# A change to a kernel

A Trainium2 kernel in Tile for eight cores. Each change is traced through the code before it is run; then its result is given, and at the end why.

## The inputs

From the reference program:

~~~python
kernel_name = 'mk_xattn_ffn_d1_seqx_r4_db638b'
~~~

The reference program's inputs, by name, type and shape, before any split over the cores:

~~~text
x: bfloat16 [16, 256, 256]
ctx_1024: bfloat16 [16, 256, 256]
L0_xattn_igate_kernel: bfloat16 [768, 8]
L0_xattn_igate_bias: bfloat16 [8]
L0_xattn_fgate_kernel: bfloat16 [768, 8]
L0_xattn_fgate_bias: bfloat16 [8]
L0_xattn_outnorm_weight: bfloat16 [8, 32]
L0_ffn_w12: bfloat16 [8, 1024, 256]
L0_ffn_w3: bfloat16 [8, 256, 512]
L0_ffn_gate_w: bfloat16 [8, 256]
~~~

## The kernel

This version passes the check below. Parts that the changes do not touch are left out, as marked.

~~~python
import math
from contextlib import ExitStack
import concourse.bass as bass
import concourse.tile as tile
from concourse import mybir
from concourse.libnrt import PhysicalAddress, get_dma_mask_from_physical, logical_to_physical_core_id
BF = mybir.dt.bfloat16
F32 = mybir.dt.float32
U32 = mybir.dt.uint32
I32 = mybir.dt.int32
ALU = mybir.AluOpType
ACT = mybir.ActivationFunctionType
AX = mybir.AxisListType
ENG = mybir.EngineType
GROUPS = [list(range(8))]
MESH = ("core_a", "core_b", "hbm")
C = 64
def input_shard_spec():
    return {
        "x": (MESH, None, None),
        "ctx_1024": (MESH, None, None),
        "L0_ffn_w12": (MESH, None, None),
        "L0_ffn_w3": (MESH, None, None),
    }
WEIGHT = {
# ... lines 26 to 266 left out
class Plan:
    LAT = {"P": 0.2, "A": 0.13, "D": 0.13, "G": 0.15}
    def __init__(self, banks, free):
        self.banks = {k: [0.0] * n for k, n in banks.items()}
        self.free = dict(free)
        self.ops, self.tiles, self.hints, self.boost = {}, {}, [], {}
    def op(self, name, eng, fn, deps=(), acq=(), uses=(), at=0.0, tail=0.0, every=False):
        assert name not in self.ops, name
        for tag, tile in acq:
            self.tiles[tile] = dict(tag=tag, users=set())
            uses = (*uses, tile)
        self.ops[name] = dict(eng=eng, fn=fn, deps=list(deps), acq=acq, uses=uses, at=at, tail=tail, every=every)
    def run(self):
        ops = self.ops
        for n, o in ops.items():
            for u in o["uses"]:
                self.tiles[u]["users"].add(n)
        succ = {n: [] for n in ops}
        for n, o in ops.items():
            for d in o["deps"]:
                succ[d].append(n)
        for a, b in self.hints:
            succ[a].append(b)
        memo = {}
        def path(n):
            if n not in memo:
                memo[n] = ops[n]["tail"] + min(ops[n]["eng"].values()) + 0.13 + max((path(m) for m in succ[n]), default=0.0)
            return memo[n]
        for n in ops:
            path(n)
        for n in ops:
            memo[n] += self.boost.get(n, 0.0)
        end, eng_of, todo = {}, {}, list(ops)
        while todo:
            cand = []
            for n in todo:
                o = ops[n]
                if any(d not in end for d in o["deps"]):
                    continue
                t = o["at"]
                t = max([t] + [min(self.banks[tag]) for tag, _ in o["acq"]])
                if t == math.inf:
                    continue
                best = None
                if o["every"]:
                    st = max([t, max(self.free.values()) - 1.0] + [end[d] for d in o["deps"]])
                    best = (st, "D", min(o["eng"].values()))
                for e, dur in () if o["every"] else o["eng"].items():
                    last = [end_ + 0.15 for u in o["uses"] for e_, end_ in self.tiles[u].get("last", {}).items() if e_ != e]
                    st = max([t, *last, self.free[e]] + [end[d] + (self.LAT[eng_of[d]] if eng_of[d] != e else 0.1 * (e != "P")) for d in o["deps"]])
                    if best is None or st + dur < best[0] + best[2]:
                        best = (st, e, dur)
                cand.append((best, n))
            assert cand, todo
            t0 = min(c[0][0] for c in cand)
            (st, e, dur), n = max((c for c in cand if c[0][0] <= t0 + 0.1), key=lambda c: memo[c[1]])
            for (s2, e2, d2), m in cand:
                if e2 == e and memo[m] > memo[n] and s2 < st + 0.5 * dur:
                    (st, e, dur), n = (s2, e2, d2), m
            o = ops[n]
            for tag, tile in o["acq"]:
                slots = self.banks[tag]
                k = slots.index(min(slots))
                slots[k] = math.inf
                self.tiles[tile]["slot"] = k
            if e == "P":
                self.idle(st - self.free[e])
            o["fn"](e, 0.0)
            self.free[e] = end[n] = st + dur
            if o["every"]:
                for k in self.free:
                    self.free[k] = max(self.free[k] + dur, st)
            eng_of[n] = e
            todo.remove(n)
            for u in o["uses"]:
                x = self.tiles[u]
                x["users"].discard(n)
                x.setdefault("last", {})[e] = st + dur
                x["end"] = max(x.get("end", 0.0), st + dur)
                if not x["users"]:
                    self.banks[x["tag"]][x["slot"]] = x["end"] + 0.1
def kernel(tc, ins, outs):
    nc = tc.nc
    V, S, G, T = nc.vector, nc.scalar, nc.gpsimd, nc.tensor
    out = outs[0]
    x, ctx = ins["x"], ins["ctx_1024"]
    pre = "L0_xattn_"
    HL = 0.5 * math.log(32.0)
    with (
        tc.sbuf_pool(name="const", bufs=1) as cp,
        tc.sbuf_pool(name="work", bufs=2) as wp,
        tc.psum_pool(name="psA", bufs=2) as psA,
        tc.psum_pool(name="psB", bufs=2) as psB,
        tc.psum_pool(name="psH", bufs=1) as psH,
        tc.psum_pool(name="psM", bufs=1) as psM,
        ExitStack() as stack,
    ):
        x_sb = cp.tile([128, 4, 256], BF, name="x_sb")
        c_sb = cp.tile([128, 4, 256], BF, name="c_sb")
        wraw = cp.tile([128, 2, 6, 8], BF, name="wraw")
        w12_sb = cp.tile([128, 8, 256], BF, name="w12_sb")
        w3_sb = cp.tile([128, 2, 512], BF, name="w3_sb")
        braw = cp.tile([48, 1], BF, name="braw")
        ow_sb = cp.tile([128, 256], BF, name="ow_sb")
        gw_sb = cp.tile([8, 256], BF, name="gw_sb")
        xv = x[:, :, :].rearrange("b (s p) d -> p b s d", p=128)
        for b in range(2):
            nc.sync.dma_start(out=x_sb[:, 2 * b : 2 * b + 2], in_=xv[:, b])
        nc.scalar.dma_start(out=c_sb[:], in_=ctx[:, :, :].rearrange("b (s p) d -> p (b s) d", p=128))
        nc.sync.dma_start(out=wraw[:, 0], in_=ins[pre + "fgate_kernel"][:, :].rearrange("(k p) n -> p k n", p=128))
        nc.sync.dma_start(out=wraw[:, 1], in_=ins[pre + "igate_kernel"][:, :].rearrange("(k p) n -> p k n", p=128))
        nc.sync.dma_start(out=w12_sb[:], in_=ins["L0_ffn_w12"][0, :, :].rearrange("(j p) d -> p j d", p=128))
        nc.sync.dma_start(out=w3_sb[:], in_=ins["L0_ffn_w3"][0, :, :].rearrange("(j p) d -> p j d", p=128))
        stack.enter_context(tc.manual_schedule(engines={ENG.DVE, ENG.PE, ENG.Activation, ENG.Pool}))
        S.preload_act_table_set("natural_log_exp_and_others")
        G.memset(braw[:], 0.0)
        for b in range(2):
            for r0, nm in ((0, "fgate_bias"), (32, "igate_bias")):
                nc.sync.dma_start(
                    out=braw[r0 + 8 * b : r0 + 8 * b + 8, 0:1], in_=ins[pre + nm][:].rearrange("(n o) -> n o", o=1)
                )
        nc.sync.dma_start(out=gw_sb[:], in_=ins["L0_ffn_gate_w"][:, :])
        nc.sync.dma_start(
            out=ow_sb[:], in_=ins[pre + "outnorm_weight"][:, :].rearrange("h d -> (h d)").partition_broadcast(128)
        )
        dif = cp.tile([128, 128], F32, name="dif")
        iotaC = cp.tile([128, C], BF, name="iotaC")
        iota8 = cp.tile([128, 2, 8], F32, name="iota8")
        d16 = cp.tile([128, 16], F32, name="d16")
        ident = cp.tile([128, 128], BF, name="ident")
        identf = cp.tile([128, 128], F32, name="identf")
        neg = cp.tile([128, 4, 128], BF, name="neg")
        tri = cp.tile([128, 128], BF, name="tri")
        cen = cp.tile([128, 128], BF, name="cen")
        bm = cp.tile([128, 4], F32, name="bm")
        zero = cp.tile([128, 1], F32, name="zero")
        ones = cp.tile([128, 1], BF, name="ones")
        most = cp.tile([1, 2], I32, name="most")
        over = cp.tile([1, 1], I32, name="over")
        sel16 = cp.tile([128, 16], F32, name="sel16")
        sel = cp.tile([128, 16, 128], BF, name="sel")
        m2 = cp.tile([128, 256], BF, name="m2")
        wz = cp.tile([128, 2, 6, 48], BF, name="wz")
        bias = cp.tile([48, 1], F32, name="bias")
        v1 = cp.tile([128, 4, 8, 33], BF, name="v1")
        cTm = [cp.tile([128, 4, 2, 256], BF, name=f"cTm{b}") for b in range(2)]
        sb_ = [cp.tile([128, 2, 4, 33], BF, name=f"sb{b}") for b in range(2)]
        st6 = cp.tile([128, 4, 6], F32, name="st6")
        mv = cp.tile([128, 4, 2], F32, name="mv")
        lnv = cp.tile([128, 4], F32, name="lnv")
        rs = cp.tile([128, 4], F32, name="rs")
        q_sb = cp.tile([128, 4, 256], BF, name="q_sb")
        cT = [cp.tile([128, 2, 256], BF, name=f"cT{b}") for b in range(2)]
        qT = [cp.tile([128, 2, 256], BF, name=f"qT{b}") for b in range(2)]
        wT = [cp.tile([128, 1024], BF, name=f"wT{k}") for k in range(3)]
        wall = [cp.tile([128, 8, 1024], BF, name=f"wall{k}") for k in range(3)]
        af = cp.tile([16, 256], F32, name="af")
        mf = cp.tile([16, 256], F32, name="mf")
        ef = cp.tile([16, 256], F32, name="ef")
        lf = cp.tile([16, 256], F32, name="lf")
        cs = cp.tile([16, 256], F32, name="cs")
        av = cp.tile([16, 256], F32, name="av")
        mm = cp.tile([16, 256], F32, name="mm")
        rr = cp.tile([16, 4, 128], F32, name="rr")
        ig = cp.tile([16, 128], F32, name="ig")
        aT = cp.tile([128, 2, 16], F32, name="aT")
        wf = cp.tile([128, 4, 16], F32, name="wf")
        gsum = cp.tile([8, 1], F32, name="gsum")
        gwc = cp.tile([8, 256], F32, name="gwc")
        gwT = cp.tile([128, 2, 8], F32, name="gwT")
        o_sb = [cp.tile([128, 2, 256], BF, name=f"o_sb{b}") for b in range(2)]
        oall = [cp.tile([128, 8, 512], BF, name=f"oall{b}") for b in range(2)]
        cc = stack.enter_context(
            tc.collective(replica_groups=GROUPS, shared_outs=[w[:] for w in wall] + [o[:] for o in oall], sems=5)
        )
        def send_weights(k):
            inc = cc.remote_dma_broadcast_einops(wall[k][:], wT[k][:], remote_sem=cc.sems[k], repeat="R p f -> S p R f")
            cc.wait_inc(cc.sems[k], inc, acquire=[wall[k][:]])
        def transp(ps, src, b):
            for dt in range(2):
                for st in range(2):
                    T.transpose(ps[:, dt, 128 * st : 128 * st + 128], src[:, 2 * b + st, 128 * dt : 128 * dt + 128], ident[:])
        def masked_keys(t):
            for b in range(2):
                for k in range(4):
                    rows, cols = slice(32 * k, 32 * k + 32), slice(128 * t, 128 * t + 128)
                    G.tensor_copy(cTm[b][rows, k, :, cols], cT[b][rows, :, cols])
        wm = psM.tile([128, 512], F32, name="rt")[:, 0:128]
        def warm(n):
            for _ in range(int(n)):
                T.matmul(wm, ident[:], ident[:], start=True, stop=True, skip_group_check=True)
        G.iota(dif[:], [[1, 128]], base=0, channel_multiplier=-1, allow_small_or_imprecise_dtypes=True)
        G.iota(d16[:], [[1, 16]], base=0, channel_multiplier=-1, allow_small_or_imprecise_dtypes=True)
        G.memset(zero[:], 0.0)
        G.memset(ones[:], 1.0)
        G.memset(wz[:], 0.0)
        G.memset(cen[:], 0.0)
        G.memset(bm[:], 0.0)
        for k in range(4):
            G.memset(cen[32 * k : 32 * k + 32, 32 * k : 32 * k + 32], -1.0 / 32.0)
            G.memset(bm[32 * k : 32 * k + 32, k : k + 1], 1.0)
        G.memset(v1[:, :, :, 32:33], 1.0)
        for b in range(2):
            for g in range(2):
                c0 = 32 * g + 8 * b
                G.tensor_copy(wz[:, b, :, c0 : c0 + 8], wraw[:, g])
        G.memset(m2[:], 0.0)
        G.memset(cTm[0][:], 0.0)
        G.memset(cTm[1][:], 0.0)
        V.tensor_scalar(ident[:], dif[:], 0.0, None, ALU.is_equal)
        warm(24)
        V.tensor_scalar(sel16[:], d16[:], 0.0, None, ALU.is_equal)
        V.scalar_tensor_tensor(sel16[:], d16[:], -32.0, sel16[:], ALU.is_equal, ALU.add)
        V.tensor_scalar(identf[:], dif[:], 0.0, None, ALU.is_equal)
        V.tensor_scalar(tri[:], dif[:], 0.0, None, ALU.is_gt)
        for i in range(4):
            V.bn_stats(st6[:, i], x_sb[:, i])
        for i in range(4):
            V.bn_aggr(mv[:, i], st6[:, i])
        S.mul(sel[:], sel16[:].unsqueeze(2).to_broadcast([128, 16, 128]), -1.0)
        S.activation(lnv[:], mv[:, :, 1], ACT.Ln, bias=1e-5)
        S.activation(rs[:], lnv[:], ACT.Exp, scale=-0.5)
        V.tensor_tensor(cen[:], cen[:], ident[:], ALU.add)
        pc = [psA.tile([128, 2, 256], BF, name="pm") for _ in range(2)]
        for b in range(2):
            transp(pc[b], c_sb, b)
        for b in range(2):
            S.copy(cT[b][:], pc[b][:])
        warm(12)
        for i in range(4):
            V.tensor_scalar(q_sb[:, i], x_sb[:, i], mv[:, i, 0:1], rs[:, i : i + 1], ALU.subtract, ALU.mult)
        gp = psM.tile([48, 256], F32, name="yp")
        pq_ = [psB.tile([128, 2, 256], BF, name="pq") for _ in range(2)]
        for b in range(2):
            transp(pq_[b], q_sb, b)
            for k in range(2, 6):
                T.matmul(gp[:], wz[:, b, k], cT[b][:, k % 2], start=(b == 0 and k == 2), stop=False)
        n = 8
        H0 = psH.tile([128, 512], F32, name="H0")
        vp = [H0[:].rearrange("p (i c) -> p i c", i=2), psH.tile([128, 2, 256], F32, name="H1")[:]]
        S.copy(qT[0][:], pq_[0][:])
        V.tensor_copy(qT[1][:], pq_[1][:])
        pw = [psA.tile([128, 1024], BF, name="pm") for _ in range(2)]
        for j in range(8):
            T.transpose(pw[0][:, 128 * j : 128 * j + 128], w12_sb[:, j, 0:128], ident[:])
        for b in range(2):
            for k in range(2):
                T.matmul(gp[:], wz[:, b, k], qT[b][:, k], start=False, stop=(n == 11))
                n += 1
        for j in range(8):
            T.transpose(pw[1][:, 128 * j : 128 * j + 128], w12_sb[:, j, 128:256], ident[:])
        halves = [slice(0, 128), slice(128, 256)]
        V.tensor_copy(bias[:], braw[:])
        V.tensor_reduce(gsum[:], gw_sb[:], AX.X, ALU.add)
        V.scalar_tensor_tensor(gwc[:], gsum[:].to_broadcast([8, 256]), -1.0 / 256.0, gw_sb[:], ALU.mult, ALU.add)
        V.tensor_copy(wT[0][:], pw[0][:])
        V.tensor_scalar(mf[:], gp[0:16], bias[0:16], 0.0, ALU.add, ALU.min)
        V.tensor_scalar(neg[:], dif[:].unsqueeze(1).to_broadcast([128, 4, 128]), 0.0, -1e30, ALU.is_lt, ALU.mult)
        for c in halves:
            S.activation(af[:, c], gp[0:16, c], ACT.Abs, bias=bias[0:16])
            S.activation(ef[:, c], af[:, c], ACT.Exp, scale=-1.0)
            S.activation(lf[:, c], ef[:, c], ACT.Ln, bias=1.0)
        S.activation(ig[:], gp[32:48, 128:256], ACT.Identity, bias=bias[32:48])
        for i in range(4):
            for dt in range(2):
                T.matmul(
                    vp[i // 2][:, i % 2, 128 * dt : 128 * dt + 128],
                    cT[i // 2][:, dt, 128 * (i % 2) : 128 * (i % 2) + 128],
                    cen[:], start=True, stop=True,
                )
        pw2 = psM.tile([128, 1024], BF, name="rt")
        for ht in range(4):
            for j in range(2):
                T.transpose(pw2[:, 256 * ht + 128 * j : 256 * ht + 128 * j + 128], w3_sb[:, j, 128 * ht : 128 * ht + 128], ident[:])
        wm = psA.tile([128, 512], F32, name="pm")[:, 0:128]
        warm(14)
        masked_keys(0)
        send_weights(0)
        masked_keys(1)
        def forget(c):
            first = cs[:, 127:128] if c.start else 0.0
            V.tensor_tensor_scan(cs[:, c], mf[:, c], lf[:, c], first, ALU.add, ALU.subtract)
            if c.start:
                V.tensor_tensor(av[:, c], ig[:], cs[:, c], ALU.subtract)
            else:
                V.scalar_tensor_tensor(av[:, c], gp[32:48, c], bias[32:48], cs[:, c], ALU.add, ALU.subtract)
        def largest(c):
            V.tensor_tensor_scan(mm[:, c], av[:, c], av[:, c], mm[:, 127:128] if c.start else -3.0e38, ALU.max, ALU.max)
        def m2_rows(c):
            V.tensor_copy(m2[0:16, c], mm[:, c])
            V.tensor_tensor(m2[32:48, c], mm[:, c], m2[0:16, c], ALU.subtract)
        forget(halves[0])
        largest(halves[0])
        m2_rows(halves[0])
        for j in range(2):
            S.copy(v1[:, 2 * j : 2 * j + 2, :, 0:32], vp[j].rearrange("p i (h d) -> p i h d", h=8))
        S.copy(wT[1][:], pw[1][:])
        S.copy(wT[2][:], pw2[:])
        send_weights(1)
        send_weights(2)
        for b in range(2):
            G.memset(sb_[b][:], 0.0)
        G.iota(iotaC[:], [[1, C]], base=-256, channel_multiplier=0, allow_small_or_imprecise_dtypes=True)
        G.iota(iota8[:, 0], [[1, 8]], base=0, channel_multiplier=0, allow_small_or_imprecise_dtypes=True)
        G.iota(
            iota8[:, 1].rearrange("p (a j) -> p a j", j=2), [[2, 4], [-1, 2]], base=1, channel_multiplier=0,
            allow_small_or_imprecise_dtypes=True,
        )
        tps = psM.tile([128, 128], F32, name="yp")
        gps = tps[:, 96:112].rearrange("p (a e) -> p a e", a=2)
        tps = tps[:, 0:96].rearrange("p (a e) -> p a e", a=6)
        for dt in range(2):
            T.transpose(gps[:, dt], gwc[:, 128 * dt : 128 * dt + 128], identf[0:8, 0:8])
        T.transpose(tps[:, 0], av[:, 0:128], identf[0:16, 0:16])
        warm(13)
        V.tensor_scalar(aT[:, 0], tps[:, 0], -HL, None, ALU.add)
        V.tensor_copy(gwT[:], gps)
        forget(halves[1])
        largest(halves[1])
        m2_rows(halves[1])
        x1 = cp.tile([128, 4, 256], F32, name="x1")
        xln = cp.tile([128, 4, 256], BF, name="xln")
        names = set()
        def sb(name, shape, dt=F32):
            return cp.tile(shape, dt, name=name)
        def tt(e, *args):
            {"D": V, "G": G}[e].tensor_tensor(*args)
        def copy(e, o_, i_):
            V.tensor_copy(o_, i_) if e == "D" else S.copy(o_, i_)
        plan = Plan(
            banks={"pm": 2, "pq": 2, "H0": 1, "H1": 1, "rt": 1, "yp": 1, "hid": 4, "sl": 4},
            free={"P": 12.64, "A": 13.1, "D": 14.15, "G": 14.1},
        )
        op = plan.op
        ps = {}
        pools = {"pm": psA, "pq": psB, "H0": psH, "H1": psH, "rt": psM, "yp": psM}
        def opens(tag, key, shape, dt=F32):
            if tag == "H0":
                ps[key] = H0[:, 0:264].rearrange("p (h d) -> p h d", h=8) if len(shape) == 3 and shape[1] == 8 else H0[:].rearrange("p (i c) -> p i c", i=2)
                return ps[key]
            ps[key] = pools[tag].tile(shape, dt, name=tag)
            return ps[key]
        def idle(t):
            tag = next((k for k in ("yp", "rt") if plan.banks[k][0] <= plan.free["P"]), None)
            if t > 0.14 and tag and "0.h03" not in ps:
                w = psM.tile([128, 512], F32, name=tag)
                for _ in range(max(1, int(0.8 * t / 0.0667))):
                    T.matmul(w[:, 0:128], ident[:], ident[:], start=True, stop=True, skip_group_check=True)
        plan.idle = idle
        ps["tps"] = tps
        M0 = mm[:, 127:128]
        plan.tiles["tps"] = dict(tag="yp", users=set(), slot=0)
        plan.banks["yp"][0] = math.inf
        def rr_(e, idle):
            V.tensor_scalar(rr[:, 0], av[:, 0:128], M0, HL, ALU.subtract, ALU.subtract)
            V.tensor_scalar(rr[:, 1], mm[:, 128:256], -1.0, M0, ALU.mult, ALU.add)
            V.scalar_tensor_tensor(rr[:, 2:4].rearrange("p a c -> p (a c)"), mm[:], -1.0, cs[:], ALU.mult, ALU.subtract)
        def rrT(e, idle):
            for st in range(4):
                T.transpose(tps[:, 2 + st], rr[:, st], identf[0:16, 0:16])
        op("avT", {"P": 0.05}, lambda e, i: T.transpose(tps[:, 1], av[:, 128:256], identf[0:16, 0:16]), uses=["tps"], at=13.8)
        op("aT1", {"D": 0.08}, lambda e, i: V.tensor_scalar(aT[:, 1], tps[:, 1], -HL, None, ALU.add), ["avT"], uses=["tps"])
        op("rr", {"D": 0.74}, rr_)
        op("rrT", {"P": 0.15}, rrT, ["rr"], uses=["tps"])
        op("wf", {"A": 0.1}, lambda e, i: S.activation(wf[:], tps[:, 2:6], ACT.Exp), ["rrT"], uses=["tps"])
        op("wfm", {"D": 0.09}, lambda e, i: V.tensor_scalar(wf[:, 2:4], wf[:, 2:4], 4e12, None, ALU.min), ["wf"])
        def attention(z):
            q = f"{z}."
            sl = slice(128 * z, 128 * z + 128)
            D = [sb(f"{q}D{g}", [128, 4, 128], BF) for g in range(4)]
            Cm = [sb(f"{q}Cm{g}", [128, 4, 128], BF) for g in range(4)]
            def state(u):
                w = f"{q}{u}"
                hd = slice(8 * u, 8 * u + 8)
                v1s = sb(w + "v1s", [128, 8, 33], BF)
                hs = sb(w + "hs", [128, 8, 33], BF)
                op(
                    w + "st1", {"D": 0.34, "G": 0.6},
                    lambda e, i: tt(e, v1s[:], v1[:, 2 * u], wf[:, 0, hd].unsqueeze(2).to_broadcast([128, 8, 33]), ALU.mult), ["wf"],
                )
                def sp(e, idle):
                    t = opens("yp", w + "sp", [128, 2, 4, 33])
                    for dt in range(2):
                        T.matmul(t[:, dt], c_sb[:, 2 * u, 128 * dt : 128 * dt + 128], v1s[:, 4 * dt : 4 * dt + 4], start=True, stop=True)
                op(w + "sp", {"P": 0.14}, sp, [w + "st1"], acq=[("yp", w + "sp")])
                def sbm(e, idle):
                    if e == "D":
                        V.tensor_tensor(
                            sb_[u][:], ps[w + "sp"][:], bm[:].unsqueeze(1).unsqueeze(3).to_broadcast([128, 2, 4, 33]), ALU.mult
                        )
                        return
                    for k in range(4):
                        S.copy(sb_[u][32 * k : 32 * k + 32, :, k], ps[w + "sp"][32 * k : 32 * k + 32, :, k])
                op(w + "sbm", {"D": 0.34, "A": 0.44}, sbm, [w + "sp"], uses=[w + "sp"])
                def hp(e, idle):
                    t = opens("yp", w + "hp", [128, 8, 33])
                    for dt in range(2):
                        T.matmul(t[:, 4 * dt : 4 * dt + 4], qT[u][:, dt, 128:256], sb_[u][:, dt], start=True, stop=True)
                op(w + "hp", {"P": 0.14}, hp, [w + "sbm"], acq=[("yp", w + "hp")])
                op(
                    w + "hs", {"D": 0.34},
                    lambda e, i: V.tensor_tensor(
                        hs[:], ps[w + "hp"][:], wf[:, 1, hd].unsqueeze(2).to_broadcast([128, 8, 33]), ALU.mult
                    ),
                    [w + "hp"], uses=[w + "hp"],
                )
                op(
                    w + "st4", {"P": 0.14},
                    lambda e, i: T.matmul(ps[f"{q}H{u}"][:, :, 0:33], ident[:], hs[:], start=False, stop=True, skip_group_check=True),
                    [w + "hs", f"{q}pv{2 * u + 1}"], uses=[f"{q}H{u}"],
                )
            for g in range(4):
                u, k = g // 2, g % 2
                def pm(e, idle, g=g, u=u, k=k):
                    p = opens("pm", f"{q}pm{g}", [128, 4, 128])
                    for j in range(4):
                        T.matmul(p[:, j], sel[:, 8 * u + 4 * k + j], m2[:, sl], start=(j == 0), stop=False, skip_group_check=True)
                    T.matmul(p[:], ident[:], neg[:], start=False, stop=True, skip_group_check=True)
                def pq(e, idle, g=g, u=u, k=k):
                    p = opens("pq", f"{q}pq{g}", [128, 4, 128])
                    for j in range(4):
                        T.matmul(p[:, j], cTm[u][:, j, k, sl], qT[u][:, k, sl], start=True, stop=True)
                def ex(e, idle, js, g=g, u=u, k=k):
                    for j in js:
                        bh = 8 * u + 4 * k + j
                        S.activation(D[g][:, j], ps[f"{q}pm{g}"][:, j], ACT.Exp, bias=aT[:, z, bh : bh + 1])
                def pv(e, idle, g=g, u=u, k=k):
                    if k == 0:
                        opens(f"H{u}", f"{q}H{u}", [128, 8, 33])
                    for j in range(4):
                        h = 4 * k + j
                        T.matmul(
                            ps[f"{q}H{u}"][:, h, 0:33], Cm[g][:, j], v1[:, 2 * u + z, h],
                            start=(h == 0), stop=(z == 0), skip_group_check=True,
                        )
                op(f"{q}pm{g}", {"P": 0.53}, pm, at=14.35 * z, acq=[("pm", f"{q}pm{g}")])
                op(f"{q}pq{g}", {"P": 0.26}, pq, acq=[("pq", f"{q}pq{g}")])
                if z == 0:
                    op(f"{q}ex{g}", {"A": 1.0}, lambda e, i, ex=ex: ex(e, i, range(4)), [f"{q}pm{g}"], uses=[f"{q}pm{g}"])
                else:
                  op(f"{q}ey{g}", {"A": 0.5}, lambda e, i, ex=ex: ex(e, i, (0, 1)), [f"{q}pm{g}", "aT1"], uses=[f"{q}pm{g}"])
                  op(f"{q}ex{g}", {"A": 0.5}, lambda e, i, ex=ex: ex(e, i, (2, 3)), [f"{q}ey{g}"], uses=[f"{q}pm{g}"])
                op(
                    f"{q}Cm{g}", {"D": 0.6}, lambda e, i, g=g: V.tensor_tensor(Cm[g][:], D[g][:], ps[f"{q}pq{g}"][:], ALU.mult),
                    [f"{q}ex{g}", f"{q}pq{g}"], uses=[f"{q}pq{g}"],
                )
                if k == 0:
                    op(f"{q}pv{g}", {"P": 0.12}, pv, [f"{q}Cm{g}"], acq=[(f"H{u}", f"{q}H{u}")])
                else:
                    op(f"{q}pv{g}", {"P": 0.12}, pv, [f"{q}Cm{g}", f"{q}pv{g - 1}"], uses=[f"{q}H{u}"])
            if z:
# ... lines 718 to 720 left out
            for t in range(2):
# ... lines 722 to 727 left out
                t_ = sb(r + "t", [128, 256])
                done = f"{q}{t}st4" if z else f"{q}pv{2 * t + 1}"
                def n1(e, idle, n=n, hk=hk, hd=hd):
                    V.scalar_tensor_tensor(n[:], ps[hk][:, :, 32], -1.0, wf[:, 2 + z, hd], ALU.mult, ALU.max)
# ... lines 732 to 740 left out
                op(r + "n2", {"D": 0.08}, lambda e, i, n=n, hk=hk: V.tensor_tensor(n[:], n[:], ps[hk][:, :, 32], ALU.max), [r + "n1"], uses=[hk])
                op(r + "n3", {"D": 0.07}, lambda e, i, n=n: V.tensor_scalar(n[:], n[:], 1e-6, 1e-3, ALU.add, ALU.mult), [r + "n2"])
                op(r + "n4", {"D": 0.08}, lambda e, i, n=n: V.tensor_tensor(n[:], n[:], n[:], ALU.mult), [r + "n3"])
                op(r + "red", {"D": 0.34}, lambda e, i, ssq=ssq, sq=sq: V.tensor_reduce(ssq[:], sq[:], AX.X, ALU.add), [r + "sq"])
                op(
                    r + "vr", {"D": 0.08},
                    lambda e, i, vr=vr, ssq=ssq, n=n: V.scalar_tensor_tensor(vr, ssq[:], 1.0 / 32.0, n[:], ALU.mult, ALU.add),
                    [r + "red", r + "n4"],
                )
# ... lines 750 to 754 left out
                op(
                    r + "t", {"D": 0.34} if z == 0 else {"D": 0.34, "G": 0.6},
                    lambda e, i, t_=t_, hw=hw, rh=rh: tt(
                        e, t_[:].rearrange("p (h d) -> p h d", h=8), hw[:], rh.unsqueeze(2).to_broadcast([128, 8, 32]), ALU.mult
                    ),
                    [r + "rh" if z == 0 else q + "rh", r + "hw"],
                )
                op(
                    r + "x1", {"D": 0.34, "G": 0.6},
                    lambda e, idle, t_=t_, i=i: tt(e, x1[:, i], t_[:], x_sb[:, i], ALU.add), [r + "t"],
                )
        def rsqrt(name, y, v, shape, deps):
            t = sb(name + "_t", shape)
            yi = y[:].bitcast(I32)
            steps = [
                lambda e, i: V.tensor_scalar(yi, v[:].bitcast(I32), 1, None, ALU.logical_shift_right),
                lambda e, i: V.tensor_scalar(yi, yi, -1.0, float(0x5F3759DF), ALU.mult, ALU.add),
            ] + 2 * [
                lambda e, i: V.tensor_tensor(t[:], y[:], y[:], ALU.mult),
                lambda e, i: V.scalar_tensor_tensor(t[:], t[:], -0.5, v[:], ALU.mult, ALU.mult),
                lambda e, i: V.scalar_tensor_tensor(y[:], t[:], 1.5, y[:], ALU.add, ALU.mult),
            ]
            for k, fn in enumerate(steps):
                last = k == len(steps) - 1
                op(name if last else f"{name}_{k}", {"D": 0.08}, fn, deps)
                deps = [f"{name}_{k}"]
        GTAG = ("pq", "pq")
        YTAG = (("yp", "H1"), ("yp", "rt"))
        def router(b):
# ... lines 784 to 793 left out
            GT = sb(q + "GT", [128, 2, 4, 128], BF)
            for t in range(2):
                r, i = f"{q}{t}.", 2 * t + b
                def xps(e, idle, t=t, i=i):
                    if t == 0:
                        opens("rt", q + "rt", [128, 2, 256])
                    p = ps[q + "rt"]
                    for dt in range(2):
                        T.transpose(p[:, t, 128 * dt : 128 * dt + 128], x1[:, i, 128 * dt : 128 * dt + 128], identf[:])
                def stats(e, idle, t=t, i=i):
                    S.activation(junk[:], x1[:, i], ACT.Copy, scale=1.0 / 256.0, accum_out=mv2[:, t, 0:1])
                    S.activation(junk[:], x1[:, i], ACT.Square, scale=1.0 / 16.0, accum_out=mv2[:, t, 1:2])
                if t == 0:
                    op(r + "xps", {"P": 0.3}, xps, [r + "x1"], acq=[("rt", q + "rt")])
                else:
                    op(r + "xps", {"P": 0.3}, xps, [r + "x1", q + "0.xps"], uses=[q + "rt"])
                op(
                    r + "xT", {"A": 0.26, "D": 0.33},
                    lambda e, i, t=t: copy(e, xT[:, t].rearrange("p a c -> p (a c)"), ps[q + "rt"][:, t]), [r + "xps"], uses=[q + "rt"],
                )
                op(r + "stats", {"A": 0.83}, stats, [r + "x1"])
            def var(e, idle):
                V.tensor_tensor(ve[:], mv2[:, :, 0], mv2[:, :, 0], ALU.mult)
                V.tensor_tensor(ve[:], mv2[:, :, 1], ve[:], ALU.subtract)
                V.tensor_scalar(ve[:], ve[:], 0.0, 1e-5, ALU.max, ALU.add)
            op(q + "var", {"D": 0.36}, var, [q + "0.stats", q + "1.stats"])
            sc = lambda: ps[q + "rt"][:, 0, 0:32].rearrange("p (a e) -> p a e", a=4)
            def sps(e, idle):
                p = sc()
                for t in range(2):
                    for dt in range(2):
                        T.matmul(p[:, t], xT[:, t, dt], gwT[:, dt], start=(dt == 0), stop=(dt == 1), skip_group_check=True)
            def mxix(e, idle):
                for t in range(2):
                    V.max(mx[:, t], sc()[:, t])
                for t in range(2):
                    V.max_index(ix[:, t], mx[:, t], sc()[:, t])
            op(q + "sps", {"P": 0.93}, sps, [q + "0.xT", q + "1.xT"], uses=[q + "rt"])
            op(q + "mxix", {"D": 0.35}, mxix, [q + "sps"], uses=[q + "rt"])
            def mk1(e, idle):
                V.tensor_tensor(
                    mk[:], iota8[:].unsqueeze(2).to_broadcast([128, 2, 2, 8]),
                    ix[:, :, 0:2].unsqueeze(3).to_broadcast([128, 2, 2, 8]), ALU.is_equal,
                )
                V.tensor_tensor(msk[:], mk[:, :, 0], mk[:, :, 1], ALU.add)
            pps = lambda: sc()[:, 2:4]
            op(q + "mk", {"D": 0.32}, mk1, [q + "mxix"])
# ... lines 841 to 844 left out
            op(
                q + "posm", {"D": 0.09},
                lambda e, i: V.scalar_tensor_tensor(posm[:], msk[:], -256.0, pps(), ALU.mult, ALU.add), [q + "pps"], uses=[q + "rt"],
            )
            for t in range(2):
# ... lines 850 to 857 left out
            if b == 0:
                def rs(e, idle):
                    S.activation(ve[:], ve[:], ACT.Ln)
                    S.activation(rs2[:], ve[:], ACT.Exp, scale=-0.5)
                op(q + "rs2", {"A": 0.3}, rs, [q + "var"])
            else:
                rsqrt(q + "rs2", rs2, ve, [128, 2], [q + "var"])
            op(
# ... lines 866 to 868 left out
            def xl(e, idle, t):
                if e == "D":
                    V.tensor_scalar(xln[:, 2 * t + b], x1[:, 2 * t + b], rs2[:, t : t + 1], nb[:, t : t + 1], ALU.mult, ALU.add)
                else:
                    S.activation(xln[:, 2 * t + b], x1[:, 2 * t + b], ACT.Identity, scale=rs2[:, t : t + 1], bias=nb[:, t : t + 1])
            for t in range(2):
                op(f"{q}{t}.xln", {"A": 0.49, "D": 0.32}, lambda e, i, t=t: xl(e, i, t), [q + "nb"])
            def dd_(e, idle):
                V.tensor_tensor(dd[:], mx[:, :, 1], mx[:, :, 0], ALU.subtract)
                V.tensor_tensor(dd[:], dd[:], rs2[:], ALU.mult)
            def pp_(e, idle):
                V.tensor_scalar(pp[:, :, 0], ee[:], -0.5, 0.5, ALU.mult, ALU.add)
                V.tensor_scalar(pp[:, :, 1], ee[:], 0.5, 0.5, ALU.mult, ALU.add)
            def tw_(e, idle):
                V.tensor_tensor(tk[:], mk[:], pp[:].unsqueeze(3).to_broadcast([128, 2, 2, 8]), ALU.mult)
                V.tensor_tensor(tw[:], tk[:, :, 0], tk[:, :, 1], ALU.add)
            op(q + "dd", {"D": 0.27}, dd_, [q + "rs2", q + "mxix"])
            op(q + "ee", {"A": 0.1}, lambda e, i: S.activation(ee[:], dd[:], ACT.Tanh, scale=0.5), [q + "dd", "tbl"])
            op(q + "pp", {"D": 0.2}, pp_, [q + "ee"])
            op(q + "tw", {"D": 0.32}, tw_, [q + "pp", q + "mk"])
            for t in range(2):
# ... lines 890 to 894 left out
                def gtp(e, idle, t=t):
                    if t == 0:
                        opens(GTAG[b], q + "gtp", [128, 2, 4, 128], BF)
                    for p in range(4):
                        T.transpose(ps[q + "gtp"][:, t, p], Gw[:, t, 2 * p : 2 * p + 2].rearrange("p e c -> p (e c)"), ident[:])
                if t == 0:
                    op(q + "0.gtp", {"P": 0.26}, gtp, [q + "0.Gw"], acq=[(GTAG[b], q + "gtp")])
                else:
                    op(q + "1.gtp", {"P": 0.26}, gtp, [q + "1.Gw", q + "0.gtp"], uses=[q + "gtp"])
            op(q + "GT", {"A": 0.9, "D": 0.6}, lambda e, i: copy(e, GT[:], ps[q + "gtp"][:]), [q + "1.gtp"], uses=[q + "gtp"])
            return Gb, GT, posm, tw
        def experts(b, Gb, GT, posm, tw):
            q = f"{b}."
            xg = sb(q + "xg", [128, 2, 4, 4, C], BF)
            for st in range(2):
                for dt in range(2):
                    g = f"{q}ga{st}{dt}"
                    tag = "pm" if dt == 0 else "pq"
                    def ga(e, idle, st=st, dt=dt, g=g, tag=tag):
                        p = opens(tag, g, [128, 4, 2, C])
                        T.matmul(p[:], xln[:, 2 * st + b, 128 * dt : 128 * dt + 128], Gb[:, st], start=True, stop=True)
                    def xgc(e, idle, st=st, dt=dt, g=g):
                        copy(e, xg[:, dt, :, 0:4:3] if st == 0 else xg[:, dt, :, 2:0:-1], ps[g][:])
                    op(g, {"P": 0.27}, ga, [f"{q}{st}.xln", f"{q}{st}.G"], acq=[(tag, g)])
                    op(f"{q}xg{st}{dt}", {"A": 0.48, "D": 0.6}, xgc, [g], uses=[g])
            for e_ in range(8):
                p, j = e_ // 2, e_ % 2
                def f1(e, idle, half, e_=e_, p=p, j=j):
                    tag = "pq" if half else "pm"
                    hp = opens(tag, f"{q}h{half}{e_}", [128, 4, 2 * C])
                    for ht in range(4):
                        for dt in range(2):
                            c0 = 512 * half + 128 * ht
                            T.matmul(
                                hp[:, ht], wall[dt][:, e_, c0 : c0 + 128],
                                xg[:, dt, p, 2 * j : 2 * j + 2].rearrange("p a c -> p (a c)"),
                                start=(dt == 0), stop=(dt == 1), skip_group_check=True,
                            )
                def f2(e, idle, e_=e_, p=p, j=j):
                    hid = ring("hid", f"{q}hid{e_}")
                    if j == 0:
                        opens(YTAG[b][p % 2], f"{q}yp{p}", [128, 2, 256])
                    for ht in range(4):
                        T.matmul(
                            ps[f"{q}yp{p}"][:, j], hid[:, ht], wall[2][:, e_, 256 * ht : 256 * ht + 256],
                            start=(ht == 0), stop=(ht == 3), skip_group_check=True,
                        )
                xd = [f"{q}xg{st}{dt}" for st in range(2) for dt in range(2)]
                order = [f"{q}h0{e_ - 1}"] if e_ else ["0.h07"] if b else []
                yorder = [f"{q}y{e_ - 1}"] if e_ else ["0.y7"] if b else []
                horder = [f"{q}hd{e_ - 1}"] if e_ else ["0.hd7"] if b else []
                op(f"{q}h0{e_}", {"P": 0.53}, lambda e, i, f1=f1: f1(e, i, 0), xd + order, acq=[("pm", f"{q}h0{e_}")], at=21.0)
                op(f"{q}h1{e_}", {"P": 0.53}, lambda e, i, f1=f1: f1(e, i, 1), [f"{q}h0{e_}"] + ([f"{q}h1{e_ - 1}"] if e_ else []), acq=[("pq", f"{q}h1{e_}")])
                op(
                    f"{q}si{e_}", {"A": 0.48},
                    lambda e, i, e_=e_: S.activation(ring("sl", f"{q}sl{e_}")[:], ps[f"{q}h0{e_}"][:], ACT.Silu),
                    [f"{q}h0{e_}"] + (["tbl"] if b == 0 and e_ == 0 else []) + ([f"{q}si{e_ - 1}"] if e_ else []),
                    uses=[f"{q}h0{e_}"], acq=[("sl", f"{q}sl{e_}")],
                )
# ... lines 954 to 962 left out
                else:
                    op(f"{q}y{e_}", {"P": 0.53}, f2, [f"{q}hd{e_}", f"{q}y{e_ - 1}"], uses=[f"{q}yp{p}", f"{q}hid{e_}"])
                    Y = sb(f"{q}Y{p}", [128, 2, 256], BF)
                    def sc(e, idle, p=p, Y=Y):
                        if p == 0:
                            opens(f"H{b}", q + "acc", [128, 2, 256])
                        for st in range(2):
                            T.matmul(
                                ps[q + "acc"][:, st], GT[:, st, p], Y[:, st],
                                start=(p == 0 and st == 0), stop=(p == 3), skip_group_check=True,
                            )
                    op(
                        f"{q}Ya{p}", {"A": 0.48, "D": 0.6}, lambda e, i, Y=Y, p=p: copy(e, Y[0:64], ps[f"{q}yp{p}"][0:64]),
                        [f"{q}y{e_}"], uses=[f"{q}yp{p}"],
                    )
                    op(
                        f"{q}Yb{p}", {"A": 0.48, "D": 0.6},
                        lambda e, i, Y=Y, p=p: copy(e, Y[64:128, 1::-1], ps[f"{q}yp{p}"][64:128]), [f"{q}y{e_}"], uses=[f"{q}yp{p}"],
                    )
                    d = [f"{q}Ya{p}", f"{q}Yb{p}", q + "GT"]
                    if p == 0:
                        op(f"{q}sc0", {"P": 0.27}, sc, d, acq=[(f"H{b}", q + "acc")])
                    else:
                        op(f"{q}sc{p}", {"P": 0.27}, sc, d + [f"{q}sc{p - 1}"], uses=[q + "acc"])
            op(
                q + "o", {"D": 0.6},
                lambda e, i: V.tensor_tensor(o_sb[b][:], x1[:, b::2], ps[q + "acc"][:], ALU.add),
                [q + "sc3", "rest"], uses=[q + "acc"],
            )
# ... lines 992 to 1013 left out
        F = dict(
# ... lines 1015 to 1017 left out
        def rest(e, idle):
            n = nc.values_load(over[0:1, 0:1], engines=[ENG.DVE, ENG.PE, ENG.Activation, ENG.Pool, ENG.SP])
            bank = lambda shape, dt=F32: psM.tile(shape, dt, name="rt")
            with tc.If(n > C):
                for b, (_, _, posm, tw) in enumerate((r0, r1)):
                    G.memset(F["Gb"], 0.0)
                    G.memset(F["Gw"], 0.0)
                    V.tensor_scalar(F["pos"][:], posm[:], -float(C), None, ALU.add)
                    V.tensor_copy(F["tw"][:], tw[:])
                    for j in range(2):
                        V.tensor_scalar(F["pos"][:, 1, j::2], posm[:, 1, 1 - j :: 2], -float(C), None, ALU.add)
                        V.tensor_copy(F["tw"][:, 1, j::2], tw[:, 1, 1 - j :: 2])
                    for t in range(2):
# ... lines 1031 to 1037 left out
                    with tc.For_i(0, 8, 1) as k:
# ... lines 1039 to 1048 left out
                        for t in range(2):
                            T.transpose(p[0 : 2 * C, t], F["Gw"][:, t, one].rearrange("p k a c -> p (k a c)"), ident[:])
                        V.tensor_copy(F["GT"][0 : 2 * C], p[0 : 2 * C])
                        for half in range(2):
# ... lines 1053 to 1060 left out
                            if half == 0:
                                S.activation(F["sl"][:], p[:], ACT.Silu)
                            else:
                                V.tensor_tensor(F["hid"][:], F["sl"][:], p[:], ALU.mult)
                        p = bank([128, 256])
# ... lines 1066 to 1072 left out
                        for t in range(2):
                            T.matmul(p[:, t], F["GT"][0 : 2 * C, t], F["y"][0 : 2 * C], start=True, stop=True, skip_group_check=True)
                        V.tensor_tensor(x1[:, b::2], x1[:, b::2], p[:], ALU.add)
        op("over", {"D": 0.08}, lambda e, i: V.tensor_reduce(over[:], most[:], AX.X, ALU.max), ["0.most", "1.most"])
        op(
# ... lines 1078 to 1081 left out
        def ring(tag, tile):
            return rings[tag][plan.tiles[tile]["slot"]]
# ... lines 1084 to 1096 left out
~~~

## The check

Each version is built for the chip and then run in the instruction-level simulator with its race detector on. The run must end, and the outputs must be finite and agree with the reference within bounds. A version can fail by a data race, a semaphore race, a deadlock, NaN or inf, wrong values, a read of memory that it has not written, or a refusal by the build. The simulator fills memory that was never written with NaN and refuses most reads of bytes that still belong to an earlier tile. Tile gives a tile its slot at its first write; tiles of one tag take their slots in the order in which the code first writes them, while other ready work may be reordered; a deadlock over slots is found when the kernel is built. The race detector takes semaphore waits and drains, with what follows from them, as order. Queue order serves between TensorE's matmuls and transposes, except in the row-tile case below; on another engine it does not order a compute instruction's write after an earlier compute instruction's read, whatever the distance. It also counts as data races, when nothing orders them, two engines on one PSUM bank and 32-partition quadrant, reads included; two matmuls from different row tiles of one tiling mode into one bank and quadrant; and two Pool instructions in which different Q7 cores both read or both write the same 16 partitions, the cores being counted from each operand's start partition. A wait on an engine's compute instruction covers its earlier compute instructions. Most reads of SBUF or PSUM bytes last written under another tensor's name are refused, padding included.

## Change 1, to the kernel above

~~~diff
--- before.py
+++ after.py
@@ -428,7 +428,7 @@
         av = cp.tile([16, 256], F32, name="av")
         mm = cp.tile([16, 256], F32, name="mm")
         rr = cp.tile([16, 4, 128], F32, name="rr")
-        ig = cp.tile([16, 128], F32, name="ig")
+        gsb = cp.tile([48, 256], F32, name="gsb")
         aT = cp.tile([128, 2, 16], F32, name="aT")
         wf = cp.tile([128, 4, 16], F32, name="wf")
         gsum = cp.tile([8, 1], F32, name="gsum")
@@ -507,26 +507,25 @@
         S.copy(qT[0][:], pq_[0][:])
         V.tensor_copy(qT[1][:], pq_[1][:])
         pw = [psA.tile([128, 1024], BF, name="pm") for _ in range(2)]
-        for j in range(8):
-            T.transpose(pw[0][:, 128 * j : 128 * j + 128], w12_sb[:, j, 0:128], ident[:])
         for b in range(2):
             for k in range(2):
                 T.matmul(gp[:], wz[:, b, k], qT[b][:, k], start=False, stop=(n == 11))
                 n += 1
+        for j in range(8):
+            T.transpose(pw[0][:, 128 * j : 128 * j + 128], w12_sb[:, j, 0:128], ident[:])
         for j in range(8):
             T.transpose(pw[1][:, 128 * j : 128 * j + 128], w12_sb[:, j, 128:256], ident[:])
         halves = [slice(0, 128), slice(128, 256)]
         V.tensor_copy(bias[:], braw[:])
         V.tensor_reduce(gsum[:], gw_sb[:], AX.X, ALU.add)
         V.scalar_tensor_tensor(gwc[:], gsum[:].to_broadcast([8, 256]), -1.0 / 256.0, gw_sb[:], ALU.mult, ALU.add)
-        V.tensor_copy(wT[0][:], pw[0][:])
-        V.tensor_scalar(mf[:], gp[0:16], bias[0:16], 0.0, ALU.add, ALU.min)
         V.tensor_scalar(neg[:], dif[:].unsqueeze(1).to_broadcast([128, 4, 128]), 0.0, -1e30, ALU.is_lt, ALU.mult)
+        S.activation(af[:], gp[0:16], ACT.Abs, bias=bias[0:16])
+        V.tensor_scalar(gsb[:], gp[:], bias[:], None, ALU.add)
+        V.tensor_scalar(mf[:], gsb[0:16], 0.0, None, ALU.min)
         for c in halves:
-            S.activation(af[:, c], gp[0:16, c], ACT.Abs, bias=bias[0:16])
             S.activation(ef[:, c], af[:, c], ACT.Exp, scale=-1.0)
             S.activation(lf[:, c], ef[:, c], ACT.Ln, bias=1.0)
-        S.activation(ig[:], gp[32:48, 128:256], ACT.Identity, bias=bias[32:48])
         for i in range(4):
             for dt in range(2):
                 T.matmul(
@@ -546,15 +545,13 @@
         def forget(c):
             first = cs[:, 127:128] if c.start else 0.0
             V.tensor_tensor_scan(cs[:, c], mf[:, c], lf[:, c], first, ALU.add, ALU.subtract)
-            if c.start:
-                V.tensor_tensor(av[:, c], ig[:], cs[:, c], ALU.subtract)
-            else:
-                V.scalar_tensor_tensor(av[:, c], gp[32:48, c], bias[32:48], cs[:, c], ALU.add, ALU.subtract)
+            V.tensor_tensor(av[:, c], gsb[32:48, c], cs[:, c], ALU.subtract)
         def largest(c):
             V.tensor_tensor_scan(mm[:, c], av[:, c], av[:, c], mm[:, 127:128] if c.start else -3.0e38, ALU.max, ALU.max)
         def m2_rows(c):
             V.tensor_copy(m2[0:16, c], mm[:, c])
             V.tensor_tensor(m2[32:48, c], mm[:, c], m2[0:16, c], ALU.subtract)
+        S.copy(wT[0][:], pw[0][:])
         forget(halves[0])
         largest(halves[0])
         m2_rows(halves[0])
~~~

### Trace

1. Hunks in order.
- Hunk 1: `ig` [16,128] F32 is replaced by `gsb` [48,256] F32 in the const pool. This is 1024 bytes a partition in place of 512.
- Hunk 2a: the four closing `gp` matmuls move ahead of the `pw[0]` transposes on PE. Tags touched: `yp` (gp) and `pm` (pw).
- Hunk 2b: `V.tensor_copy(wT[0][:], pw[0][:])` is removed from its place before the sends.
- Hunk 2c: `af` becomes one 256-wide ScalarE read of `gp`. `gsb` is a VectorE read of all 48 rows of `gp`, and `mf` now comes from `gsb`. The `ig` activation goes.
- Hunk 3: `av` is `gsb[32:48, c]` minus `cs` for both halves. `S.copy(wT[0][:], pw[0][:])` is added after `m2_rows` is defined and before `forget(halves[0])`.

2. Space: 512 bytes a partition of growth is small. The name `ig` has no remaining printed use, since its only reader was the branch removed from `forget`. Nothing dangles.

3. Does moving the matmuls break the accumulation count? `n` starts at 8 and the loops give 8, 9, 10, 11. `stop=(n == 11)` falls on b=1, k=1, as before. `start` fell on the first trip of the earlier loop (b=0, k=2), and no other group opens in gp's bank: H0, H1 and `pm` are other tiles. The transposes that now follow write `pw[0]` only. The loop reads `qT[0]` and `qT[1]`, both written by copies earlier in the code. The group closes correctly.

4. Does `gsb` have a writer for every row read? `V.tensor_scalar(gsb[:], gp[:], bias[:], None, ALU.add)` writes rows 0 to 47, columns 0 to 255. gp's rows 16 to 31 come from columns of `wz` zeroed by `G.memset(wz[:], 0.0)`. `bias` is copied from `braw[:]`, whose 48 rows are cleared by `G.memset(braw[:], 0.0)` before the bias loads. All rows are therefore finite. `mf` reads rows 0:16, and `av` reads rows 32:48 in columns 0:128 and then 128:256. One PSUM input goes to VectorE, with an F32 output, which is legal.

5. ScalarE (`af`) and VectorE (`gsb`) both read gp's bank and quadrant 0. The Trainium skill's PSUM page counts read against read as a collision. Tile serializes two engines on one bank within one tensor, so an order exists between them. The later gp read by `forget` is gone, which leaves fewer accesses to that bank.

6. `ef` and `lf` still run by halves from a full `af`: first trip columns 0:128, last trip 128:256. `mf` is min(gp+bias, 0), the same value as before, and `av` is gp+bias−cs, also as before. The arithmetic agrees.

7. `V.tensor_tensor(av[:, c], gsb[32:48, c], cs[:, c], ALU.subtract)` has two SBUF inputs, at partitions 32 and 0. Is this refused, or can it hang? The skill's VectorE page says the compiler back end refuses a `tensor_tensor` with differing SBUF start partitions, and that such an instruction can hang with a later one. The removed line `V.scalar_tensor_tensor(av[:, c], gp[32:48, c], bias[32:48], cs[:, c], ...)` already had SBUF inputs at 32 (the pointer scalar) and 0, a pair that the same refusal test names. That version built, so this check does not seem to apply the test. For the hang, Tile makes the later VectorE instructions that could hang wait. A small doubt remains about a refusal for two tensor inputs.

8. Slots of `pm`: two banks, first writes in the order pc[0], pc[1], pw[0], pw[1], then the `wm` tile of `warm(14)`. `wm` needs pw[0] or pw[1] to be released. Formerly the VectorE copy of pw[0] released it. Now the release hangs on `S.copy(wT[0][:], pw[0][:])`, later in code, with pw[1] released later still by `S.copy(wT[1][:], pw[1][:])`. Can PE and ScalarE wait on each other? ScalarE's last items before that copy are `af`, `ef` and `lf`. They need gp, whose matmuls precede `warm(14)` on PE. The pw[0] transposes also precede it. ScalarE therefore reaches the copy without PE passing `warm(14)`. The first `v1` copy needs the `vp` matmuls, which also precede the warm-up. No cycle arises from this part.

9. Who writes `wT[0]` before its first read? The code order from `warm(14)` on is: `masked_keys(0)`, `send_weights(0)`, `masked_keys(1)`, the definitions of `forget`, `largest` and `m2_rows`, and only then `S.copy(wT[0][:], pw[0][:])`. `send_weights(0)` runs at its call and issues `cc.remote_dma_broadcast_einops(wall[k][:], wT[k][:], ...)` with k=0, which reads all of wT[0]: 128 partitions by 1024 BF.

10. Is there another writer of wT[0] before that call? The printed writers are the removed `V.tensor_copy(wT[0][:], pw[0][:])` and the added `S.copy`. The tile is made by `wT = [cp.tile(...) for k in range(3)]` with no memset, and nothing else in the printed body names wT[0].

11. Could Tile order the send after the copy anyway? Dependencies follow accesses in the order traced. The send comes first, so the later copy is a write after a read: the copy waits for the send, not the reverse. The removed VectorE copy carried the only read-after-write wait of send 0. The send therefore reads a tile that no instruction has written, on every core and every schedule. For comparison, `send_weights(1)` and `send_weights(2)` still stand after the copies of wT[1] and wT[2].

12. With the send ahead of the copy, does step 8 change? The copy also waits for the send's read of wT[0], and the send's operands need nothing from PE or ScalarE; Pool's `masked_keys(0)` ahead of it needs the `cT` copies, which stand earlier on ScalarE. No cycle is added through the printed lines. The internals of the collective's send are partly left out and are not guessed at.

13. Weighing: the slots, the accumulation and the `gsb` rows close. The unequal quadrants in `av` leave a small chance of a refusal. The certain fault is the broadcast of wT[0] ahead of its only write: the bytes are unwritten, and the tile has no slot before its first write. The forecast is a refusal of that read as never-written memory, before any NaN could travel through `wall[0]` to the outputs.

Verdict before the run: it reads memory that it has not written, or goes out of bounds (chance of passing: 3 in 100).

### Result

The version read memory that it had not written, or went out of bounds.

~~~text
concourse.bass_interp.WorkerFailure: Worker process crashed during simulation: 6 (exit code 1), 7 (exit code 1)
Worker 6 raised RuntimeError: Attempt to read data for sbuf tensor wT0_170 (id: 47) accessed memory that's uninitialized
(The other workers' errors are in this exception's `raised`, and on stderr.)
~~~

## Trying a fix

Steps 9 to 11 found it. Workers 6 and 7 crashed; worker 6 names `wT_170`'s full form `wT0_170` (id 47), the tile `wT[0]`, as uninitialized: `send_weights(0)` reads it ahead of its only write. The copy, kept on ScalarE, must precede both that send and the third `pm` tile.

~~~diff
--- before.py
+++ after.py
@@ -527,4 +527,5 @@
             S.activation(ef[:, c], af[:, c], ACT.Exp, scale=-1.0)
             S.activation(lf[:, c], ef[:, c], ACT.Ln, bias=1.0)
+        S.copy(wT[0][:], pw[0][:])
         for i in range(4):
             for dt in range(2):
@@ -552,5 +553,4 @@
             V.tensor_copy(m2[0:16, c], mm[:, c])
             V.tensor_tensor(m2[32:48, c], mm[:, c], m2[0:16, c], ALU.subtract)
-        S.copy(wT[0][:], pw[0][:])
         forget(halves[0])
         largest(halves[0])
~~~

All 1024 columns of `wT[0]` are now written before the send, which therefore waits for the copy. The copy needs only the `pw[0]` transposes, earlier on PE, and frees a `pm` slot before `warm(14)`, so no cycle arises. No tile is added. The build already accepted `av` with inputs at partitions 32 and 0. What remains is a fault past the send that the first run did not reach, such as a race over gp's bank. Chance of passing: 90 in 100.

The patched version passed the check.

The pass confirms that the copy now precedes the send; the two hunks ran together, and not on a chip. It cures the fault and gives up the copy's later place. Corrections: "`wT_170`'s full form" is no name in the message, which has `wT0_170`; "third `pm` tile" is the fifth, and step 8 found no cycle, so no "must"; "needs only the `pw[0]` transposes" omits the `ef`/`lf` work ahead on ScalarE.

## Why change 1 failed

Two things decide the case: the check refuses a read of memory never written, and Tile takes its dependencies from accesses in code order. Before the change, the VectorE copy stood ahead of `send_weights(0)` and gave the send its wait. By the code a chip would be harmed too: the send would push whatever bytes lay in `wT[0]` into `wall[0]`, which the expert matmuls use as weights (not run).

The trace in hindsight. The forecast was right. Step 9 decided it by setting the code order of send and copy side by side; steps 10 and 11 closed the escapes, another writer and an order supplied by Tile. The patched version keeps the `gsb[32:48, c]` minus `cs[:, c]` operands and passes, so step 7's doubt about a refusal is settled for this check; the run says nothing about the chip, where the quadrant rule that step 7 cites still stands. Step 12 left the collective's internals aside, and the finding did not need them.

To carry over. When a change moves a write to a tile later in the code, look for every read of that tile between the old and new places, including one inside a helper call, such as a send taking its index as an argument. Under Tile a read traced before the write gets no wait for it.
